# A change to a kernel

A Trainium2 kernel in raw Bass. Each change is traced through the code before it is run; then its result is given, and at the end why.

## The inputs

From the reference program:

~~~python
kernel_name = 'mk_metaformer_d4_conv_nchw256_r4_2789e0'
~~~

The reference program's inputs, by name, type and shape:

~~~text
x: float32 [4, 64, 16, 16]
L0_conv_W: float32 [64, 64]
L0_conv_b: float32 [64]
L0_ffn_Wr: float32 [64, 8]
L0_ffn_br: float32 [8]
L0_ffn_W1: float32 [8, 64, 128]
L0_ffn_b1: float32 [8, 128]
L0_ffn_W2: float32 [8, 128, 64]
L0_ffn_b2: float32 [8, 64]
L0_ffn_gamma: float32 [64]
L0_ffn_beta: float32 [64]
L1_conv_w1: float32 [64, 64, 1, 1]
L1_conv_b1: float32 [64]
L1_conv_w3: float32 [64, 64, 3, 3]
L1_conv_b3: float32 [64]
L1_conv_w5: float32 [64, 64, 5, 5]
L1_conv_b5: float32 [64]
L1_conv_wq: float32 [32, 64, 1, 1]
L1_conv_bq: float32 [32]
L1_conv_wk: float32 [32, 64, 1, 1]
L1_conv_bk: float32 [32]
L1_conv_wv: float32 [64, 64, 1, 1]
L1_conv_bv: float32 [64]
L1_conv_sigma: float32 []
L1_conv_ca_w1: float32 [4, 64, 1, 1]
L1_conv_ca_w2: float32 [64, 4, 1, 1]
L1_conv_sa_w: float32 [1, 2, 7, 7]
L1_conv_tail_w: float32 [64, 128, 1, 1]
L1_conv_tail_b: float32 [64]
L1_ffn_Wg: float32 [64, 8]
L1_ffn_bg: float32 [8]
L1_ffn_W1: float32 [8, 64, 256]
L1_ffn_b1: float32 [8, 256]
L1_ffn_W2: float32 [8, 256, 64]
L1_ffn_b2: float32 [8, 64]
L2_conv_conv_w: float32 [64, 256]
L2_conv_gamma: float32 [64]
L2_conv_beta: float32 [64]
L2_ffn_gate_w: float32 [64, 8]
L2_ffn_gate_b: float32 [8]
L2_ffn_W1: float32 [8, 64, 128]
L2_ffn_b1: float32 [8, 128]
L2_ffn_W2: float32 [8, 128, 64]
L2_ffn_b2: float32 [8, 64]
L3_conv_Wk: float32 [64, 64]
L3_conv_bk: float32 [64]
L3_conv_Wq: float32 [64, 64]
L3_conv_bq: float32 [64]
L3_conv_Wv: float32 [64, 64]
L3_conv_bv: float32 [64]
L3_conv_Wr: float32 [64, 64]
L3_conv_br: float32 [64]
L3_conv_w_dw: float32 [64, 2]
L3_ffn_gate_w: float32 [64, 8]
L3_ffn_gate_b: float32 [8]
L3_ffn_W1: float32 [8, 64, 128]
L3_ffn_b1: float32 [8, 128]
L3_ffn_W2: float32 [8, 128, 64]
L3_ffn_b2: float32 [8, 64]
~~~

## The kernel

This version passes the check below. Parts that the changes do not touch are left out, as marked.

~~~python
import math
import numpy as np
import concourse.bass as bass
from concourse import mybir
from contextlib import ExitStack
BATCH, CH, SIDE = 4, 64, 16
PIX = SIDE * SIDE
HALVES, INNER = 2, BATCH // 2
PART = HALVES * CH
PART_SCALE = 1024.0
COLS = INNER * PIX
TILES = COLS // 128
EXPERTS, TOP_K = 8, 2
HIDDEN = [128, 256, 128, 128]
PAD_SIDE = SIDE + 4
TAPS = 25
LEVELS = 3
LN_EPS = [1e-6, 1e-5, 1e-5, 1e-6, 1e-5, 1e-6, 1e-5, 1e-6, 1e-5]
# ... lines 19 to 34 left out
        at, spans[pack] = 0, {}
# ... lines 36 to 40 left out
def metaformer(nc, a):
    F32, F16, BF16 = mybir.dt.float32, mybir.dt.float16, mybir.dt.bfloat16
    ALU, ACT, AX = mybir.AluOpType, mybir.ActivationFunctionType, mybir.AxisListType.X
    mm, tr = nc.tensor.matmul, nc.tensor.transpose
    act = nc.scalar.activation
    V, G = nc.vector, nc.gpsimd
    SPANS, WIDTHS = pack_plan()
    with ExitStack() as ctx:
        def sb(name, shape, dt=F32):
            return ctx.enter_context(nc.sbuf_tensor(name, shape, dt))
        def sem(name):
            return ctx.enter_context(nc.semaphore(name))
        both = [ctx.enter_context(nc.psum_tensor(f"banks{2 * i}{2 * i + 1}", [128, 1024], F32)) for i in range(2)]
        bank = [both[i // 2][:, (i % 2) * 512:(i % 2 + 1) * 512] for i in range(4)]
# ... lines 55 to 70 left out
        gauss = sb("gauss", [128, 2 * 2 * PIX])
        squares = sb("squares", [PART, COLS])
        rstd = sb("rstd", [PART, COLS])
        normed = 3 * [sb(f"normed{k}", [PART, COLS]) for k in range(3)]
        x = [x_in] + (3 * [sb(f"x{k}", [PART, COLS]) for k in range(3)])[:8]
        split_x = [sb(f"split_x{h}", [128, COLS], F16) for h in range(HALVES)]
        padded = [sb(f"padded{h}", [128, INNER * PAD_SIDE * PAD_SIDE], F16) for h in range(HALVES)]
        hidden = [sb(f"hidden{i}", [128, 2 * COLS]) for i in range(3)]
        idle_work = sb("idle_work", [128, 512], BF16)
        last_wide = sb("last_wide", [PART, COLS])
        rest = sb("rest", [PART, COLS])
        term = [sb(f"term{i}", [PART, COLS]) for i in range(3)]
        total = sb("total", [PART, COLS])
        def P(p, name):
            o, w = SPANS[p][name]
            return pack[p][:, o:o + w]
        def chunk(t, j):
            return t[:, j * PIX:(j + 1) * PIX]
        def tile(t, i):
# ... lines 90 to 104 stand in the diff
        S = {n: sem(n) for n in names}
        block = ctx.enter_context(nc.Block())
        @block.sync
        def _(sp):
            sp.dma_start(x_in[:, :], a["x"]).then_inc(S["x_loaded"], 16)
            sp.dma_start(pack["l0"][:, :], a["pack_l0"]).then_inc(S["l0_loaded"], 16)
            sp.dma_start(stage[0][:, :], a["w1_0"]).then_inc(S["w1_loaded0"], 16)
            sp.dma_start(w2[0][:, :], a["w2_0"]).then_inc(S["w2_loaded0"], 16)
# ... lines 113 to 117 left out
            sp.dma_start(toeplitz[:, :], a["toeplitz"]).then_inc(S["toeplitz_loaded"], 16)
            sp.dma_start(pack["l2"][:, :], a["pack_l2"]).then_inc(S["l2_loaded"], 16)
            sp.dma_start(gauss[:, :], a["gauss"]).then_inc(S["gauss_loaded"], 16)
# ... lines 121 to 123 left out
            sp.dma_start(pack["l3"][:, :], a["pack_l3"]).then_inc(S["l3_loaded"], 16)
# ... lines 125 to 132 left out
        ekey, query, qtok = mixer[0], mixer[1], mixer[2:6]
# ... lines 134 to 136 left out
        l0 = {n: sb(f"l0_{n}", [128, 32]) for n in "logit shifted prob scaled shifted2 prob2 shifted3 first second".split()}
        l0_small = {n: sb(f"l0s_{n}", [128, 8]) for n in "peak sum inv load scale peak2 sum2 inv2 peak3 behind tanh half".split()}
        l0_weight = sb("l0_weight", [128, INNER * EXPERTS])
        l0_b2s = sb("l0_b2s", [128, INNER])
# ... lines 141 to 144 left out
        rt = {n: sb(f"rt_{n}", [128, 64]) for n in "logit shifted exp eq r oh1 rest oh2 mask picked weight rem less inverse".split()}
        rs_ = {n: sb(f"rts_{n}", [128, 8]) for n in "peak at peak2 sum inv".split()}
        parts = sb("parts", [128, TILES * 128], F16)
# ... lines 148 to 157 left out
        ca_in = sb("ca_in", [8, 2])
        ca = sb("ca", [128, 4 * INNER])
        sa = sb("sa", [128, COLS])
        sa_feat = sb("sa_feat", [128, 16])
        inv_z = sb("inv_z", [128, 8])
        corner_w = sb("corner_w", [128, 4 * 128])
        corner_part = sb("corner_part", [128, 3 * 128])
        z_rows = sb("z_rows", [128, 128])
# ... lines 166 to 188 stand in the diff
        ROOTS, EXPS = "abs_reciprocal_sqrt_and_small", "exp_and_others"
        NE = EXPERTS
        def grid(ap):
            return ap.rearrange("p (y x) -> p y x", x=SIDE)
        pads = [padded[h][:, :].rearrange("p (b y x) -> p b y x", b=INNER, y=PAD_SIDE) for h in range(2)]
        def spread_to(ap, n):
            g = ap.shape[1]
            return ap.unsqueeze(2).broadcast_to([ap.shape[0], g, n])
        def repeat(ap, n):
            return ap.unsqueeze(1).broadcast_to([ap.shape[0], n, ap.shape[1]])
        def g8(ap):
            return ap.rearrange("p (g e) -> p g e", e=8)
        class Steps:
            def __init__(self, eng, name):
                self.eng, self.sem, self.n = eng, S[name], 0
            def mark(self, ins):
                ins.then_inc(self.sem, 1)
                self.n += 1
                return self.n
            def link(self, ins):
                self.mark(ins)
                self.eng.wait_ge(self.sem, self.n)
# ... lines 211 to 230 left out
        def _(pe):
            def busy(n, out):
                cols = out.shape[-1]
                for _ in range(n):
                    mm(out, idle_work[:, 0:128], idle_work[:, 0:cols], start=True, stop=True)
            def center(k, j, src, ready):
                ready(j)
                mm(bank[4 + j][:, 0:PIX], P("first", "center"), chunk(src, j), start=True, stop=True)\
                    .then_inc(S["ln_centered"], 1)
            def average(k, j):
                pe.wait_ge(S["ln_squared"], 2 * k + j + 1)
# ... lines 242 to 253 left out
            def experts(l, k):
                fc, base = fc_of[l], unit_base[l]
# ... lines 256 to 269 left out
                def up_straight(u, j):
                    e, f = divmod(u, fc)
                    at = e * HIDDEN[l] + f * 128
# ... lines 273 to 280 left out
                def up_split(u):
                    e, f = divmod(u, fc)
                    at = e * HIDDEN[l] + f * 128
# ... lines 284 to 296 left out
                def spread(e):
                    at, r = e // 2 * 128, slice(64 * (e % 2), 64 * (e % 2) + 32)
# ... lines 299 to 319 left out
                def down_scaled(e):
# ... lines 321 to 324 left out
                    for j in range(INNER):
                        for h in range(HALVES):
                            at, g = h * 512 + j * PIX, 2 * j + h
# ... lines 328 to 389 left out
            for j in range(INNER):
                pe.wait_ge(S["l0_xn"], j + 1)
                for h in range(HALVES):
                    for m in range(2):
                        at = j * PIX + m * 128
# ... lines 395 to 401 left out
                    last = mm(tile(bank[(4, 7)[j]], i), tile(normed[0], i), P("l0", "W"), start=True, stop=True)
                last.then_inc(S["l0_t"], 1)
            busy(2, bank[5][:, :])
            for j in range(INNER):
                pe.wait_ge(S["l0_t_rows"], j + 1)
                pe.wait_ge(S["l0_simsq"], 2 * j + 2)
                for m in range(2):
                    for h in range(HALVES):
                        at = (2 * j + m) * 128 + 64 * h
# ... lines 411 to 446 left out
                    last = mm(tile(bank[1], i), tile(O, i), P("l1", "wv"), start=True, stop=True)
                last.then_inc(S["v_rows_ps"], 1)
            def distances(j):
# ... lines 450 to 452 left out
                for h in range(HALVES):
                    for m in range(2):
                        at = j * PIX + m * 128
# ... lines 456 to 461 left out
                    last = tr(tile(gate_ps[j], m), tile(gated, 2 * j + m), P("l0", "identity"))
                last.then_inc(S["c_tok"], 1)
            def spatial_gates(j):
                pe.wait_ge(S["toeplitz_loaded"], 16)
                pe.wait_ge(S["sa_in"], 2 * j + 2)
                for c in range(2):
                    for n in range(2):
                        for h in range(HALVES):
                            at = 8 * j + 4 * c + 2 * n + h
# ... lines 471 to 474 left out
            def attend(j, rows_=range(4)):
                pe.wait_ge(S["v_rows"], j + 1)
                pe.wait_ge(S["attn"], 2 * j + 2)
                for r in rows_:
                    for m in range(2):
                        for h in range(HALVES):
                            i = 2 * j + h
                            at = i * 512 + m * PIX + r
# ... lines 483 to 488 left out
            def tail(j):
                pairs = [("tail0", "cbam_done", cbam), ("tail1", "nonlocal_in", nonlocal_)]
# ... lines 491 to 534 left out
            tail(1)
# ... lines 536 to 538 left out
            busy(NORM_TAIL[4], bank[0][:, :])
            experts(1, 4)
            for j in range(INNER):
                pe.wait_ge(S["x_ready"], x_count(4, j))
                mm(bank[4 + j][:, 0:PIX].rearrange("p (a y w) -> p a y w", a=2, w=SIDE), P("first", "center"),
                   chunk(x[4], j).rearrange("p (y a w) -> p a y w", a=2, w=SIDE), start=True, stop=True)\
                    .then_inc(S["ln_centered"], 1)
            averages(5)
            pe.wait_ge(S["l2_loaded"], 16)
            pe.wait_ge(S["corner_w"], 7)
            y_ps = (bank[0][:, 0:PIX], bank[2][:, 0:PIX])
            corners = normed[5][:, :].rearrange("p (a n b) -> p a b n", a=2, b=2)
            in_rows = normed[5][:, :].rearrange("p (a j y w) -> p j y a w", a=2, j=INNER, w=SIDE)
            by_row = lambda out: out.rearrange("p (y a w) -> p y a w", a=2, w=SIDE)
            pe.wait_ge(S["ln_out"], 2 * 5 + 1)
            mm(by_row(y_ps[0]), P("l2", "w0"), in_rows[:, 0], start=True, stop=False)
            pe.wait_ge(S["ln_out"], 2 * 5 + 2)
            for c in range(4):
                last = mm(bank[1][:, 0:128], corners[:, c // 2, c % 2], corner_w[:, c * 128:(c + 1) * 128],
                          start=c == 0, stop=c == 3)
            last.then_inc(S["z_ps"], 1)
            mm(by_row(y_ps[1]), P("l2", "w0"), in_rows[:, 1], start=True, stop=False)
            pe.wait_ge(S["z_rows"], 1)
            for j in range(INNER):
                r = slice(64 * j, 64 * j + 64)
                mm(y_ps[j], z_rows[r, :], P("l2", "up")[r, :], start=False, stop=True).then_inc(S["y_ps"], 1)
            busy(6, bank[3][:, :])
            pe.wait_ge(S["bn_stats"], 1)
            mm(bank[4][:, 0:2], P("l2", "pair_mean"), bn[:, 6:8], start=True, stop=True).then_inc(S["bn_ps"], 1)
            busy(11, bank[3][:, :])
            norm(6, x[5], x_ready(5))
            experts(2, 6)
# ... lines 571 to 647 stand in the diff
        def _(sc):
            sc.dma_start(pack["first"][:, :], a["pack_first"]).then_inc(S["first_loaded"], 16)
            nc.scalar.preload_act_table_set(ROOTS)
            st = Steps(sc, "act_chain")
            def square(k, j):
                sc.wait_ge(S["ln_centered"], 2 * k + j + 1)
                act(chunk(squares, j), bank[4 + j][:, 0:PIX], ACT.Square).then_inc(S["ln_squared"], 1)
            def inverse_deviation(k, j):
                sc.wait_ge(S["ln_variance"], 2 * k + j + 1)
                act(chunk(rstd, j), bank[6 + j][:, 0:PIX], ACT.Abs_reciprocal_sqrt,
                    bias=P("first", "eps6" if LN_EPS[k] == 1e-6 else "eps5")).then_inc(S["ln_rstd"], 1)
# ... lines 659 to 663 left out
            def split(k, l):
                sc.wait_ge(S["ln_out"], 2 * k + 1)
                act(chunk(split_x[0], 0)[0:64, :], chunk(normed[k], 0)[0:64, :], ACT.Copy).then_inc(S["split_act"], 1)
                nc.scalar.preload_act_table_set("gelu_and_others")
            def tanh_half(out, in_):
                return act(out, in_, ACT.Tanh, scale=0.5)
            def experts(l, between):
                fc, base = fc_of[l], unit_base[l]
                for u in range(NE * fc):
                    e, f = divmod(u, fc)
                    if u >= 3:
                        sc.wait_ge(S["moe_y"], base + u - 2)
                    sc.wait_ge(S["moe_hidden"], base + u + 1)
                    act(hidden[u % 3][:, :], both[u % 2][:, :], ACT.Gelu,
                        bias=P(f"l{l}", "e_b1")[:, e * fc + f:e * fc + f + 1]).then_inc(S["moe_gelu"], 1)
# ... lines 679 to 681 left out
                    if u and u % fc == 0 and e < (NE - 2 if l else L0_KEPT):
                        sc.wait_ge(S["moe_y"], base + u)
                        act(y_sb[e], bank[4 + e % 2][:, :], ACT.Identity, bias=P(f"l{l}", "e_b2")[:, e:e + 1])\
# ... lines 685 to 687 left out
                if l:
                    sc.wait_ge(S["moe_wide"], NE * l)
                    act(last_wide[:, :], bank[7][:, :], ACT.Copy).then_inc(S["last_wide"], 1)
                nc.scalar.preload_act_table_set(ROOTS)
            def route_exp(l):
                def step(u):
                    if u == 0:
                        sc.wait_ge(S["route_shift"], l)
                        tanh_half(rt["exp"][:, :], rt["shifted"][:, :]).then_inc(S["route_exp"], 1)
                return step
            sc.wait_ge(S["first_loaded"], 16)
            for j in range(INNER):
                square(0, j)
            for j in range(INNER):
                sc.wait_ge(S["l0_q"], j + 1)
# ... lines 703 to 706 left out
            for i in range(BATCH):
                sc.wait_ge(S["l0_sim"], i + 1)
                act(relu_sim[:, i * 512:(i + 1) * 512], bank[i][:, :], ACT.Relu).then_inc(S["l0_relu"], 1)
            sc.wait_ge(S["w1_loaded0"], 16)
            act(w1_hi[0][:, :], stage[0][:, :], ACT.Copy).then_inc(S["w1_split0"], 1)
            norm(1)
            split(1, 0)
            def image_routing(u):
# ... lines 715 to 719 left out
                elif u == 3:
                    sc.wait_ge(S["l0_exp_in"], 3)
                    tanh_half(l0_small["tanh"][:, 0:4], l0_small["behind"][:, 0:4]).then_inc(S["l0_exp"], 1)
                elif u == 5:
                    sc.wait_ge(S["l0_b2s"], 2)
                    for j in range(INNER):
                        act(chunk(term[0], j), chunk(normed[1], j), ACT.Identity, bias=l0_b2s[:, j:j + 1])\
                            .then_inc(S["l0_base"], 1)
# ... lines 728 to 732 left out
            for j in range(INNER):
                if j:
                    inverse_deviation(3, 1)
                sc.wait_ge(S["ln_out"], 2 * 3 + j + 1)
                for h in range(HALVES):
                    act(pads[h][64 * h:64 * h + 64, j, 2:2 + SIDE, 2:2 + SIDE],
                        grid(chunk(normed[3], j)[64 * h:64 * h + 64, :]), ACT.Copy).then_inc(S["v_hi"], 1)
            nc.scalar.preload_act_table_set(EXPS)
            sc.wait_ge(S["pool_setup"], SETUP)
            def similarities(j):
                sc.wait_ge(S["neg_scale"], 1)
                marks = []
                for i in (2 * j, 2 * j + 1):
                    sc.wait_ge(S["dist"], i + 1)
                    cut = slice(i * 512, (i + 1) * 512)
                    marks.append(st.mark(act(simil[:, cut], bank[4 + i][:, :], ACT.Exp, scale=neg_scale[:, 0:1])))
                for i in (2 * j, 2 * j + 1):
                    cut = slice(i * 512, (i + 1) * 512)
                    sc.wait_ge(st.sem, marks[i - 2 * j])
                    act(attn[:, cut], simil[:, cut], ACT.Exp, bias=P("first", "minus_one")).then_inc(S["attn"], 1)
            def gate_pixels(j):
                sc.wait_ge(S["sa_ps"], j + 1)
                tanh_half(chunk(sa, j), gate_ps[j][:, 0:PIX]).then_inc(S["sa_map"], 1)
            for j in range(INNER):
                sc.wait_ge(S["conv_done"], j + 1)
                act(chunk(O, j), conv_ps[j][:, 0:PIX], ACT.Identity, bias=conv_b[:, 0:1],
                    accum_out=stats[:, 2 * j:2 * j + 1]).then_inc(S["conv_out"], 1)
                sc.wait_ge(S["qk_done"], j + 1)
                act(chunk(QK, j), qk_ps[j][:, 0:PIX], ACT.Identity, bias=P("l1", "qk_b")).then_inc(S["qk_sb"], 1)
                sc.wait_ge(S["qk_sb"], j + 1)
                for h in range(HALVES):
# ... lines 764 to 767 left out
                    if h == 0:
                        sc.wait_ge(S["ca_s"], j + 1)
# ... lines 770 to 776 left out
            split(4, 1)
            experts(1, route_exp(1))
            norm(5)
            sc.wait_ge(S["bn_var"], 1)
            act(bn[:, 13:14], bn[:, 11:12], ACT.Abs_reciprocal_sqrt, bias=P("first", "eps5")).then_inc(S["bn_rstd"], 1)
            sc.wait_ge(S["bn_ab"], 2)
            act(chunk(bn_relu, 1), bank[2][:, 0:PIX], ACT.Relu, bias=bn[:, 16:17], scale=bn[:, 14:15])\
                .then_inc(S["bn_out"], 1)
            norm(6)
# ... lines 786 to 818 stand in the diff
            act(query[:, :], bank[1][:, :], ACT.Copy).then_inc(S["qc_sb"], 1)
            nc.scalar.preload_act_table_set(ROOTS)
            norm(8)
            split(8, 3)
            experts(3, route_exp(3))
        @block.vector
        def _(ve):
            st = Steps(ve, "dve_chain")
            TT, TS, STT = V.tensor_tensor, V.tensor_scalar, V.scalar_tensor_tensor
            def rmax(out, in_):
                return V.tensor_reduce(out, in_, AX, ALU.max)
            def rsum(out, in_):
                return V.tensor_reduce(out, in_, AX, ALU.add)
            def norm_chunk(k, j):
                ve.wait_ge(S["ln_rstd"], 2 * k + j + 1)
                TT(chunk(normed[k], j), bank[4 + j][:, 0:PIX], chunk(rstd, j), ALU.mult).then_inc(S["ln_out"], 1)
# ... lines 835 to 837 left out
            def split_low(k, l, j):
                for h in ((0, 1), (1, 0))[j]:
                    if (j, h) == (0, 0):
                        ve.wait_ge(S["split_act"], l + 1)
                    else:
                        ve.wait_ge(S["split_pool"], 3 * l + 1 + (j and 2 - h))
                    here, other = slice(64 * h, 64 * h + 64), slice(64 - 64 * h, 128 - 64 * h)
                    TT(chunk(split_x[h], j)[other, :], chunk(normed[k], j)[here, :], chunk(split_x[h], j)[here, :],
                       ALU.subtract).then_inc(S["split_lo"], 1)
            def first_at_peak(below, n, rank, out):
                c = lambda name: rt[name][:, 0:n]
                s = lambda name: rs_[name][:, 0:n // 8]
                st.link(STT(c("r"), below, 0.0, rank[:, 0:n], ALU.is_equal, ALU.mult))
                st.link(rmax(s("at"), g8(c("r"))))
                st.link(TT(g8(out), g8(c("r")), spread_to(s("at"), 8), ALU.is_equal))
            def without_first(values, n):
                st.link(STT(rt["rest"][:, 0:n], rt["oh1"][:, 0:n], -3e38, values, ALU.mult, ALU.add))
                st.link(rmax(rs_["peak2"][:, 0:n // 8], g8(rt["rest"][:, 0:n])))
            def exp_of(t, n):
                st.link(TS(rt["less"][:, 0:n], t, -1.0, 1.0, ALU.mult, ALU.add))
                st.link(V.reciprocal(rt["inverse"][:, 0:n], rt["less"][:, 0:n]))
                st.link(STT(t, t, 1.0, rt["inverse"][:, 0:n], ALU.add, ALU.mult))
# ... lines 860 to 899 left out
            def experts(l):
                base, k, terms = unit_base[l] + NE * fc_of[l], NE * (l - 1), (NE - 1) * l
# ... lines 902 to 950 left out
            def squared(i):
                ve.wait_ge(S["l0_relu"], i + 1)
                cut = slice(i * 512, (i + 1) * 512)
# ... lines 954 to 967 left out
            for j in range(INNER):
                ve.wait_ge(S["ln_rstd"], 2 * 1 + j + 1)
                STT(chunk(normed[1], j), bank[4 + j][:, 0:PIX], 1.0, chunk(rstd, j), ALU.mult, ALU.mult,
                    accum_out=usum[:, j:j + 1]).then_inc(S["ln_out"], 1)
# ... lines 972 to 1089 left out
            def token_features(j):
# ... lines 1091 to 1094 left out
                ve.wait_ge(st.sem, summed)
                TS(sa_feat[:, 8 * j:8 * j + 4], sa_feat[:, 8 * j:8 * j + 4], 1.0 / CH, None, ALU.mult)\
                    .then_inc(S["sa_in"], 1)
            def gate_both(j):
                ve.wait_ge(S["sa_map"], j + 1)
                STT(chunk(cbam, j), chunk(sa, j), 1.0, chunk(gated, j), ALU.add, ALU.mult).then_inc(S["cbam_done"], 1)
# ... lines 1101 to 1108 left out
            def add_input(j):
                ve.wait_ge(S["tail"], j + 1)
# ... lines 1111 to 1127 left out
            by_corner_row = normed[5][:, :].rearrange("p (a j n) -> p j a n", a=2, j=INNER)
            halves = lambda t: t.rearrange("p (a n) -> p a n", a=2)
            for j in range(INNER):
                ve.wait_ge(S["ln_rstd"], 2 * 5 + j + 1)
                TT(by_corner_row[:, j], halves(bank[4 + j][:, 0:PIX]), halves(chunk(rstd, j)), ALU.mult)\
                    .then_inc(S["ln_out"], 1)
            y_ps = (bank[0][:, 0:PIX], bank[2][:, 0:PIX])
            ve.wait_ge(S["z_ps"], 1)
            V.tensor_copy(z_rows[:, :], bank[1][:, 0:128]).then_inc(S["z_rows"], 1)
            for j in range(INNER):
                ve.wait_ge(S["y_ps"], j + 1)
                counted = st.mark(V.bn_stats(bn_parts[:, 6 * j:6 * j + 6], y_ps[j]))
            ve.wait_ge(st.sem, counted)
            V.bn_aggr(bn[:, 6:8], bn_parts[:, :]).then_inc(S["bn_stats"], 1)
            ve.wait_ge(S["bn_ps"], 1)
            ve.wait_ge(S["bn_stats"], 1)
            st.link(TT(bn[:, 10:11], bn[:, 6:7], bank[4][:, 0:1], ALU.subtract))
            STT(bn[:, 11:12], bn[:, 10:11], bn[:, 10:11], bank[4][:, 1:2], ALU.mult, ALU.add).then_inc(S["bn_var"], 1)
            st.link(TS(bn[:, 15:16], bank[4][:, 0:1], -1.0, None, ALU.mult))
            ve.wait_ge(S["l2_loaded"], 16)
            ve.wait_ge(S["bn_rstd"], 1)
            TT(bn[:, 14:15], bn[:, 13:14], P("l2", "gamma"), ALU.mult).then_inc(S["bn_ab"], 1)
            ve.wait_ge(S["bn_ab"], 1)
            STT(bn[:, 16:17], bn[:, 15:16], bn[:, 14:15], P("l2", "beta"), ALU.mult, ALU.add).then_inc(S["bn_ab"], 1)
            ve.wait_ge(S["bn_ab"], 2)
            st.link(TS(chunk(bn_relu, 0), y_ps[0], bn[:, 14:15], bn[:, 16:17], ALU.mult, ALU.add))
            STT(chunk(x[5], 0), chunk(bn_relu, 0), 0.0, chunk(x[4], 0), ALU.max, ALU.add).then_inc(S["x_ready"], 1)
            ve.wait_ge(S["bn_out"], 1)
            TT(chunk(x[5], 1), chunk(bn_relu, 1), chunk(x[4], 1), ALU.add).then_inc(S["x_ready"], 1)
            norm(6)
            route(6, 2)
# ... lines 1159 to 1216 stand in the diff
                st.mark(TT(g64(att_exp[:, j * 192:(j + 1) * 192]), g64(att_exp[:, j * 192:(j + 1) * 192]),
                           repeat(P("l3", "dw1_row"), 3), ALU.mult))
                st.link(V.reciprocal(att_inv[:, c], att_z[:, c]))
                mine = mix_sum[:, j * 64:(j + 1) * 64]
                for v in range(3):
# ... lines 1222 to 1234 stand in the diff
            experts(3)
        @block.gpsimd
        def _(po):
            po.dma_start(pack["l1"][:, :], a["pack_l1"]).then_inc(S["l1_loaded"], 16)
            po.dma_start(select[:, :], a["select"]).then_inc(S["small_loaded"], 16)
            po.dma_start(ident16[:, :], a["identity16"]).then_inc(S["small_loaded"], 16)
            po.dma_start(ca2[:, :], a["ca2"]).then_inc(S["small_loaded"], 16)
            setup = Steps(po, "pool_setup")
            G.memset(ones[:, :], 1.0).then_inc(S["ones_set"], 1)
            for h in range(HALVES):
                G.memset(padded[h][:, :], 0.0).then_inc(S["borders_zero"], 1)
                po.wait_ge(S["borders_zero"], h + 1)
            for h in range(HALVES):
# ... lines 1248 to 1255 stand in the diff
            setup.link(G.tensor_tensor(conv_b[:, :], sig2[:, :], P("l1", "cb5"), ALU.add))
            setup.link(G.tensor_scalar(P("l1", "tail0"), P("l1", "tail0"), 0.5, None, ALU.mult))
            po.wait_ge(S["conv_loaded"], 48)
            taps = conv5[:, :].rearrange("p (y x o) -> p y x o", y=5, x=5)
            t3 = conv3[:, :].rearrange("p (y x o) -> p y x o", y=3, x=3)
            for y in range(3):
                G.tensor_tensor(taps[:, 1 + y, 1:4, :], taps[:, 1 + y, 1:4, :], t3[:, y, :, :], ALU.add)\
                    .then_inc(S["pool_chain"], 1)
            po.wait_ge(S["pool_chain"], 4)
            G.tensor_tensor(taps[:, 2, 2, :], taps[:, 2, 2, :], conv1[:, :], ALU.add).then_inc(S["pool_chain"], 1)
            po.wait_ge(S["pool_chain"], 5)
            G.tensor_copy(conv_hi[:, :], conv5[:, :]).then_inc(S["conv_split"], 1)
            w = [P("l2", f"w{i + 1}") for i in range(3)]
            part = [corner_part[:, i * 128:(i + 1) * 128] for i in range(3)]
            corner = [corner_w[:, i * 128:(i + 1) * 128] for i in range(4)]
            def corner_parts():
                po.wait_ge(S["l2_loaded"], 16)
                G.tensor_tensor(part[0], w[0], w[1], ALU.add).then_inc(S["corner_w"], 1)
                G.tensor_tensor(part[1], w[0], w[1], ALU.subtract).then_inc(S["corner_w"], 1)
                G.tensor_tensor(part[2], w[1], w[0], ALU.subtract).then_inc(S["corner_w"], 1)
            def corners_01():
                po.wait_ge(S["corner_w"], 3)
                G.tensor_tensor(corner[0], part[0], w[2], ALU.add).then_inc(S["corner_w"], 1)
                G.tensor_tensor(corner[1], part[1], w[2], ALU.subtract).then_inc(S["corner_w"], 1)
            def corners_23():
                G.tensor_tensor(corner[2], part[2], w[2], ALU.subtract).then_inc(S["corner_w"], 1)
                G.tensor_tensor(corner[3], w[2], part[0], ALU.subtract).then_inc(S["corner_w"], 1)
            def gated_recall():
                po.wait_ge(S["l3_loaded"], 16)
                G.tensor_tensor(bias_out[:, :], P("l3", "br"), P("l3", "dw0"), ALU.mult).then_inc(S["pool_setup"], 1)
                G.tensor_tensor(wr_scaled[:, :], P("l3", "wr"), P("l3", "dw0_row"), ALU.mult)\
                    .then_inc(S["pool_setup"], 1)
            def split(k, l):
                for j, h in ((0, 1), (1, 1), (1, 0)):
                    po.wait_ge(S["ln_out"], 2 * k + j + 1)
                    r = slice(64 * h, 64 * h + 64)
                    G.tensor_copy(chunk(split_x[h], j)[r, :], chunk(normed[k], j)[r, :]).then_inc(S["split_pool"], 1)
            def split_low(k, l):
                po.wait_ge(S["split_pool"], 3 * l + 3)
                for h in (1, 0):
                    here, other = slice(64 * h, 64 * h + 64), slice(64 - 64 * h, 128 - 64 * h)
                    G.tensor_tensor(chunk(split_x[h], 1)[other, :], chunk(normed[k], 1)[here, :],
                                    chunk(split_x[h], 1)[here, :], ALU.subtract).then_inc(S["split_lo"], 1)
            def scale_w2():
                po.wait_ge(S["l0_weight"], 1)
                po.wait_ge(S["w2_loaded0"], 16)
                for e in (L0_KEPT + 2, L0_KEPT + 3):
                    scaled_w2(G, e).then_inc(S["l0_w2s_pool"], 1)
# ... lines 1304 to 1313 left out
            po.wait_ge(S["conv_split"], 1)
# ... lines 1315 to 1321 left out
            g64 = lambda t: t.rearrange("p (g c) -> p g c", c=64)
# ... lines 1323 to 1343 left out
def _gauss_levels():
    maps, low = [], np.eye(PIX)
    for i in range(LEVELS - 1):
# ... lines 1347 to 1361 left out
        low = nxt
    both = np.concatenate([m.T for m in maps], axis=1).astype(np.float32)
# ... lines 1364 to 1370 left out
    both = np.einsum("ay,bx->abyx", line, line).reshape(PIX // 4, PIX) * 0.5
    return _stacked_rows(both.astype(np.float32))
def kernel(**inputs):
# ... lines 1374 to 1390 left out
    tail = v["L1_conv_tail_w"][:, :, 0, 0]
# ... lines 1392 to 1439 left out
    at = np.arange(SIDE)[:, None] - np.arange(SIDE)[None, :] + 15
# ... lines 1441 to 1453 left out
~~~

## The check

Each version is built for the chip and then run in the instruction-level simulator with its race detector on. The run must end, and the outputs must be finite and agree with the reference within bounds. A version can fail by a data race, a semaphore race, a deadlock, NaN or inf, wrong values, a read of memory that it has not written, or a refusal by the build. The simulator fills memory that was never written with NaN and refuses most reads of bytes that still belong to an earlier tile. The race detector takes semaphore waits and drains, with what follows from them, as order. Queue order serves between TensorE's matmuls and transposes, except in the row-tile case below; on another engine it does not order a compute instruction's write after an earlier compute instruction's read, whatever the distance. It also counts as data races, when nothing orders them, two engines on one PSUM bank and 32-partition quadrant, reads included; two matmuls from different row tiles of one tiling mode into one bank and quadrant; and two Pool instructions in which different Q7 cores both read or both write the same 16 partitions, the cores being counted from each operand's start partition. A wait on an engine's compute instruction covers its earlier compute instructions. Most reads of SBUF or PSUM bytes last written under another tensor's name are refused, padding included.

## Change 1, to the kernel above

~~~diff
--- before.py
+++ after.py
@@ -90,15 +90,15 @@
             return t[:, i * 128:(i + 1) * 128]
         names = """act_chain ao_ps att_exp att_in att_ps attn bn_ab bn_out bn_ps bn_rstd bn_stats bn_var
             borders_zero c_tok ca_e ca_h ca_in ca_r ca_s ca_top cbam_done conv_done conv_loaded
-            conv_out conv_split corner_w ctx_ps ctx_sb dist dve_chain e_key e_lev field_bias final_ps
-            first_loaded gated_c gauss_loaded idle_work_zero k_ps l0_exp l0_exp_in l0_first l0_base l0_b2s l0_loaded l0_mixed
+            conv_out conv_split corner_w ctx_ps ctx_sb dist dve_chain e_key e_lev0 e_lev e_tok_ps field_bias final_ps
+            first_loaded gated_c gauss_loaded idle_work_zero k_ps key_peak l0_exp l0_exp_in l0_first l0_base l0_b2s l0_loaded l0_mixed
             l0_q l0_relu l0_rn l0_sim l0_simsq l0_t l0_t_rows l0_term l0_w2s l0_w2s_pool l0_weight l0_xn
-            l1_loaded l2_loaded l3_loaded lap_ps lap_sb last_wide ln_centered ln_out ln_rstd ln_squared
+            l1_loaded l2_loaded l3_loaded lap_bias lap_ps lap_sb lap_tok_ps last_wide ln_centered ln_out ln_rstd ln_squared
             ln_variance mix_ps mix_w moe_gelu moe_hidden moe_term moe_total moe_wide moe_y
             moe_y_first moe_y_sb neg_scale nonlocal_in ones_set out_stored pool_chain pool_setup q_exp q_in q_inv
             q_max q_ps q_sb qc_ps qc_sb qk_done qk_lin qk_sb qk_sq route_exp route_logits route_logits0
             route_parts routed route_rows route_shift route_transposed sa_in sa_map sa_ps small_loaded
-            split_act split_lo split_pool tail toeplitz_loaded tok_a tok_d tok_ps v3_ps v3_rows
+            split_act split_lo split_pool tail toeplitz_loaded tok_e tok_e0 tok_ek tok_l e0_ps ek_ps v3_ps v3_rows
             v_hi v_lo v_rows v_rows_ps vtok vtok_ps w1_loaded0 w1_loaded1 w1_loaded2 w1_loaded3
             w1_split0 w1_split1 w1_split2 w1_split3 w2_loaded0 w2_loaded1 w2_loaded2 w2_loaded3 x_loaded
             x_ready y_ps z_ps z_rows""".split()
@@ -166,23 +166,24 @@
         bn = sb("bn", [128, 24])
         bn_parts = sb("bn_parts", [128, 2 * 6])
         fbias = sb("fbias", [128, 8])
-        peak = sb("peak", [128, 8])
+        key_peak = sb("key_peak", [128, 2])
         Z = sb("Z", [128, 8])
         iZ = sb("iZ", [128, 8])
         spare = [buf[:, i * COLS:(i + 1) * COLS] for buf in hidden for i in range(2)]
-        elev, lap = spare[0:3], spare[3:5]
+        elev0, elev, lap = spare[0], spare[1:3], spare[3:5]
         spare = [buf[:, i * COLS:(i + 1) * COLS] for buf in (relu_sim, sq_sim) for i in range(4)]
         y_sb = spare
-        tok = dict(zip("v l1 l2 ek e0 e1 e2 value".split(), spare))
+        tok = dict(zip("v ek e0 value".split(), spare))
+        tok_e, tok_l = spare[4:6], spare[6:8]
         qs = sb("qs", [128, 24])
-        ctx_bd = sb("ctx_bd", [128, 256])
-        mix_bd = sb("mix_bd", [128, 256])
+        context = sb("context", [128, 128])
+        mix = sb("mix", [128, 128])
         att_exp = sb("att_exp", [128, 6 * 64])
         att_peak, att_bias, att_z, att_inv = (sb(f"att_{n}", [128, 6]) for n in "peak bias z inv".split())
         mix_sum = sb("mix_sum", [128, 128])
         wr_scaled = sb("wr_scaled", [128, 64])
         bias_out = sb("bias_out", [128, 1])
-        SETUP = 9
+        SETUP = 7
         L0_KEPT = 4
         w2_scaled = [buf[:, i * 256:(i + 1) * 256] for buf in (rest, last_wide) for i in range(2)]
         l0_image = l0["logit"]
@@ -571,77 +572,103 @@
             norm(7, x[6], x_ready(6))
             U = normed[7]
             pe.wait_ge(S["l3_loaded"], 16)
-            pe.wait_ge(S["gauss_loaded"], 16)
-            pe.wait_ge(S["ln_out"], 16)
-            for i in range(TILES):
-                last = tr(tile(bank[3], i), tile(U, i), P("l0", "identity"))
-            last.then_inc(S["vtok_ps"], 1)
-            mm(bank[0][:, :], P("l3", "wk"), U[:, :], start=True, stop=True).then_inc(S["k_ps"], 1)
-            pe.wait_ge(S["vtok"], 1)
-            for j in range(INNER):
+            att_ps = (bank[7], bank[0])
+            def input_tokens(j):
+                pe.wait_ge(S["ln_out"], 2 * 7 + j + 1)
+                for n in range(2):
+                    last = tr(tile(bank[j], n), tile(U, 2 * j + n), P("l0", "identity"))
+                last.then_inc(S["vtok_ps"], 1)
+            def keys(j):
+                mm(bank[2 + j][:, 0:PIX], P("l3", "wk"), chunk(U, j), start=True, stop=True).then_inc(S["k_ps"], 1)
+            def blur(j):
+                pe.wait_ge(S["vtok"], j + 1)
                 levels = lambda t: t.rearrange("p (v n) -> p v n", v=2)
                 for n in range(2):
                     lone, shared = ((slice(0, 80), slice(176, 256))[n], slice(80, 176))
-                    for cut in ((lone, shared), (shared, lone))[n]:
-                        last = mm(levels(bank[4 + j][:, :])[:, :, cut], tile(tok["v"], 2 * j + n),
-                                  levels(gauss[:, n * 512:(n + 1) * 512])[:, :, cut],
-                                  start=n == 0 or cut == lone, stop=n == 1 or cut == lone)
+                    for part in ((lone, shared), (shared, lone))[n]:
+                        last = mm(levels(bank[4 + j][:, :])[:, :, part], tile(tok["v"], 2 * j + n),
+                                  levels(gauss[:, n * 512:(n + 1) * 512])[:, :, part],
+                                  start=n == 0 or part == lone, stop=n == 1 or part == lone)
                 last.then_inc(S["lap_ps"], 1)
-            for i in range(TILES):
-                last = mm(tile(bank[1], i), tile(U, i), P("l3", "wq"), start=True, stop=True)
-            last.then_inc(S["q_ps"], 1)
-            def to_tokens(b, src):
+            def to_tokens(b, src, done):
                 for i in range(TILES):
                     last = tr(tile(bank[b], i), tile(src, i), P("l0", "identity"))
-                last.then_inc(S["tok_ps"], 1)
+                last.then_inc(S[done], 1)
+            def attention(j):
+                for v in range(LEVELS):
+                    e, low, base = (tok["e0"], tok["v"], 2 * j) if v == 0 else (tok_e[j], tok_l[j], 2 * (v - 1))
+                    for n in range(2):
+                        for h in range(HALVES):
+                            at = (base + n) * 128 + 64 * h
+                            last = mm(att_ps[j][64 * h:64 * h + 64, v * 64:(v + 1) * 64], e[:, at:at + 64],
+                                      low[:, at:at + 64], start=n == 0, stop=n == 1)
+                last.then_inc(S["att_ps"], 1)
+            input_tokens(0)
+            keys(0)
+            input_tokens(1)
+            pe.wait_ge(S["gauss_loaded"], 16)
+            blur(0)
+            keys(1)
+            blur(1)
+            pe.wait_ge(S["e_lev0"], 2)
+            pe.wait_ge(S["vtok"], 1)
+            to_tokens(0, elev0, "e0_ps")
+            for i in range(TILES):
+                last = mm(tile(bank[6], i), tile(U, i), P("l3", "wq"), start=True, stop=True)
+            last.then_inc(S["q_ps"], 1)
+            pe.wait_ge(S["lap_sb"], 1)
+            to_tokens(1, lap[0], "lap_tok_ps")
             pe.wait_ge(S["e_lev"], 2)
-            to_tokens(6, elev[0])
+            to_tokens(4, elev[0], "e_tok_ps")
+            for i in range(TILES):
+                last = mm(tile(bank[7], i), tile(U, i), P("l3", "wv"), start=True, stop=True)
+            last.then_inc(S["v3_ps"], 1)
+            pe.wait_ge(S["lap_sb"], 2)
+            pe.wait_ge(S["e_key"], 1)
+            to_tokens(2, lap[1], "lap_tok_ps")
+            pe.wait_ge(S["e_lev"], 4)
+            to_tokens(5, elev[1], "e_tok_ps")
             pe.wait_ge(S["e_key"], 2)
-            to_tokens(0, ekey)
-            for i in range(TILES):
-                last = mm(tile(bank[2], i), tile(U, i), P("l3", "wv"), start=True, stop=True)
-            last.then_inc(S["v3_ps"], 1)
-            pe.wait_ge(S["lap_sb"], 4)
-            to_tokens(7, lap[0])
+            to_tokens(3, ekey, "ek_ps")
             pe.wait_ge(S["v3_rows"], 1)
-            to_tokens(2, lap[1])
-            pe.wait_ge(S["e_lev"], 6)
-            to_tokens(3, elev[1])
-            to_tokens(4, elev[2])
-            pe.wait_ge(S["tok_a"], 2)
+            pe.wait_ge(S["tok_e0"], 1)
+            pe.wait_ge(S["tok_l"], 1)
+            pe.wait_ge(S["tok_e"], 1)
+            attention(0)
+            pe.wait_ge(S["tok_l"], 2)
+            pe.wait_ge(S["tok_e"], 2)
+            attention(1)
+            pe.wait_ge(S["q_max"], 1)
+            pe.wait_ge(S["tok_ek"], 1)
             for j in range(INNER):
                 for n in range(2):
                     for h in range(HALVES):
                         at = (2 * j + n) * 128 + 64 * h
-                        last = mm(bank[5][64 * h:64 * h + 64, j * 64:(j + 1) * 64], tok["value"][:, at:at + 64],
+                        last = mm(bank[6][64 * h:64 * h + 64, j * 64:(j + 1) * 64], tok["value"][:, at:at + 64],
                                   tok["ek"][:, at:at + 64], start=n == 0, stop=n == 1)
             last.then_inc(S["ctx_ps"], 1)
-            pe.wait_ge(S["tok_a"], 4)
-            pe.wait_ge(S["tok_d"], 2)
-            for j in range(INNER):
-                for v, (en, ln) in enumerate((("e0", "v"), ("e1", "l1"), ("e2", "l2"))):
-                    for n in range(2):
-                        for h in range(HALVES):
-                            at = (2 * j + n) * 128 + 64 * h
-                            last = mm(bank[6 + j][64 * h:64 * h + 64, v * 64:(v + 1) * 64], tok[en][:, at:at + 64],
-                                      tok[ln][:, at:at + 64], start=n == 0, stop=n == 1)
-                last.then_inc(S["att_ps"], 1)
-                if j == 0:
-                    pe.wait_ge(S["ctx_sb"], 2)
-                    for b in range(INNER):
-                        last = mm(bank[0][:, b * 64:(b + 1) * 64], ctx_bd[:, b * 128:(b + 1) * 128], wr_scaled[:, :],
-                                  start=True, stop=True)
-                    last.then_inc(S["mix_ps"], 1)
+            pe.wait_ge(S["ctx_sb"], 1)
+            for j in range(INNER):
+                for h in range(HALVES):
+                    r = slice(64 * h, 64 * h + 64)
+                    last = mm(bank[6][r, j * 64:(j + 1) * 64], context[r, j * 64:(j + 1) * 64], wr_scaled[r, :],
+                              start=True, stop=True)
+            last.then_inc(S["mix_ps"], 1)
+            busy(3, bank[4][:, :])
             pe.wait_ge(S["q_sb"], 1)
             for i in range(TILES):
                 last = tr(tile(bank[1], i), tile(qtok[3], i), P("l0", "identity"))
             last.then_inc(S["qc_ps"], 1)
-            busy(8, bank[3][:, :])
+            busy(4, bank[4][:, :])
             pe.wait_ge(S["qc_sb"], 1)
             for j in range(INNER):
-                pe.wait_ge(S["mix_w"], 2 * j + 2)
-                mm(bank[1 + j][:, 0:PIX], mix_bd[:, j * 128:(j + 1) * 128], chunk(query, j), start=True, stop=True)\
-                    .then_inc(S["final_ps"], 1)
+                pe.wait_ge(S["mix_w"], j + 1)
+                for h in range(HALVES):
+                    r = slice(64 * h, 64 * h + 64)
+                    last = mm(bank[2 + j][r, 0:PIX], mix[r, j * 64:(j + 1) * 64], chunk(query, j)[r, :], start=True, stop=True)
+                last.then_inc(S["final_ps"], 1)
+                if j == 0:
+                    busy(3, bank[4][:, :])
             norm(8, x[7], x_ready(7))
             experts(3, 8)
         @block.scalar
@@ -786,33 +813,40 @@
             split(6, 2)
             experts(2, route_exp(2))
             norm(7)
+            for j in range(INNER):
+                sc.wait_ge(S["vtok_ps"], j + 1)
+                act(chunk(tok["v"], j), bank[j][:, 0:PIX], ACT.Copy).then_inc(S["vtok"], 1)
             nc.scalar.preload_act_table_set(EXPS)
-            sc.wait_ge(S["vtok_ps"], 1)
-            act(tok["v"][:, :], bank[3][:, :], ACT.Copy).then_inc(S["vtok"], 1)
+            def exp_of(out, in_, c):
+                return act(out, in_, ACT.Exp, bias=fbias[:, c:c + 1], accum_out=Z[:, c:c + 1])
+            def levels(j):
+                sc.wait_ge(S["lap_bias"], j + 1)
+                sc.wait_ge(S["lap_sb"], j + 1)
+                for v in range(2):
+                    exp_of(chunk(elev[j], v), chunk(lap[j], v), 2 + 3 * j + 1 + v).then_inc(S["e_lev"], 1)
             sc.wait_ge(S["field_bias"], 1)
             for j in range(INNER):
-                act(chunk(elev[0], j), chunk(normed[7], j), ACT.Exp, bias=fbias[:, 2 + 3 * j:3 + 3 * j],
-                    accum_out=Z[:, 2 + 3 * j:3 + 3 * j]).then_inc(S["e_lev"], 1)
-            for j in range(INNER):
-                sc.wait_ge(S["field_bias"], 2)
-                act(chunk(ekey, j), chunk(bank[0], j), ACT.Exp, bias=fbias[:, j:j + 1], accum_out=Z[:, j:j + 1])\
-                    .then_inc(S["e_key"], 1)
-            for j in range(INNER):
-                sc.wait_ge(S["field_bias"], 3 + j)
-                for v in range(2):
-                    c = 2 + 3 * j + 1 + v
-                    act(chunk(elev[1 + v], j), chunk(lap[v], j), ACT.Exp, bias=fbias[:, c:c + 1],
-                        accum_out=Z[:, c:c + 1]).then_inc(S["e_lev"], 1)
-            for n, (b, name) in enumerate(((6, "e0"), (0, "ek"), (3, "e1"), (4, "e2"))):
-                sc.wait_ge(S["tok_ps"], (1, 2, 5, 6)[n])
-                act(tok[name][:, :], bank[b][:, :], ACT.Copy).then_inc(S["tok_a"], 1)
+                exp_of(chunk(elev0, j), chunk(normed[7], j), 2 + 3 * j).then_inc(S["e_lev0"], 1)
+            levels(0)
+            sc.wait_ge(S["e0_ps"], 1)
+            act(tok["e0"][:, :], bank[0][:, :], ACT.Copy).then_inc(S["tok_e0"], 1)
+            sc.wait_ge(S["field_bias"], 2)
+            exp_of(chunk(ekey, 0), bank[2][:, 0:PIX], 0).then_inc(S["e_key"], 1)
+            levels(1)
+            sc.wait_ge(S["e_tok_ps"], 1)
+            act(tok_e[0][:, :], bank[4][:, :], ACT.Copy).then_inc(S["tok_e"], 1)
+            exp_of(chunk(ekey, 1), bank[3][:, 0:PIX], 1).then_inc(S["e_key"], 1)
             sc.wait_ge(S["q_in"], 1)
             act(qtok[2][:, :], qtok[1][:, :], ACT.Exp).then_inc(S["q_exp"], 1)
+            sc.wait_ge(S["e_tok_ps"], 2)
+            act(tok_e[1][:, :], bank[5][:, :], ACT.Copy).then_inc(S["tok_e"], 1)
+            sc.wait_ge(S["ek_ps"], 1)
+            act(tok["ek"][:, :], bank[3][:, :], ACT.Copy).then_inc(S["tok_ek"], 1)
             for j in range(INNER):
                 sc.wait_ge(S["att_in"], j + 1)
                 for v in range(3):
                     c = 3 * j + v
-                    act(att_exp[:, c * 64:(c + 1) * 64], bank[6 + j][:, v * 64:(v + 1) * 64], ACT.Exp,
+                    act(att_exp[:, c * 64:(c + 1) * 64], (bank[7], bank[0])[j][:, v * 64:(v + 1) * 64], ACT.Exp,
                         scale=iZ[:, 2 + c:3 + c], bias=att_bias[:, c:c + 1], accum_out=att_z[:, c:c + 1])\
                         .then_inc(S["att_exp"], 1)
             sc.wait_ge(S["qc_ps"], 1)
@@ -1159,58 +1193,57 @@
             experts(2)
             norm(7)
             pairs = lambda t: t.rearrange("p (b n) -> p b n", b=INNER)
-            pk = lambda c: peak[:, c:c + 3 * (INNER - 1) + 1:3]
-            ve.wait_ge(S["ln_out"], 16)
-            st.link(rmax(pk(2), pairs(normed[7][:, :])))
-            TS(fbias[:, 2:2 + 4:3], pk(2), -1.0, None, ALU.mult).then_inc(S["field_bias"], 1)
-            ve.wait_ge(S["l3_loaded"], 16)
-            ve.wait_ge(S["k_ps"], 1)
-            st.link(rmax(peak[:, 0:2], pairs(bank[0][:, :])))
-            st.link(TS(peak[:, 0:2], peak[:, 0:2], P("l3", "bk"), None, ALU.add))
-            STT(fbias[:, 0:2], peak[:, 0:2], -1.0, P("l3", "bk").broadcast_to([128, 2]), ALU.mult, ALU.add)\
-                .then_inc(S["field_bias"], 1)
-            for j in range(INNER):
+            g64 = lambda t: t.rearrange("p (g c) -> p g c", c=64)
+            def minus_peak(out, in_):
+                return V.tensor_reduce(out, in_, AX, ALU.max, negate=True)
+            def key_peaks(j):
+                ve.wait_ge(S["k_ps"], j + 1)
+                minus_peak(key_peak[:, j:j + 1], bank[2 + j][:, 0:PIX]).then_inc(S["key_peak"], 1)
+            def details(j):
                 ve.wait_ge(S["lap_ps"], j + 1)
                 c = 2 + 3 * j + 1
-                st.mark(rmax(peak[:, c:c + 2], pairs(bank[4 + j][:, :])))
-                for v in range(2):
-                    V.tensor_copy(chunk(lap[v], j), chunk(bank[4 + j], v)).then_inc(S["lap_sb"], 1)
-                ve.wait_ge(st.sem, st.n)
-                ve.wait_ge(S["lap_sb"], 2 * j + 2)
-                TS(fbias[:, c:c + 2], peak[:, c:c + 2], -1.0, None, ALU.mult).then_inc(S["field_bias"], 1)
+                minus_peak(fbias[:, c:c + 2], pairs(bank[4 + j][:, :])).then_inc(S["lap_bias"], 1)
+                V.tensor_copy(lap[j], bank[4 + j][:, :]).then_inc(S["lap_sb"], 1)
+            ve.wait_ge(S["ln_out"], 16)
+            minus_peak(fbias[:, 2:2 + 4:3], pairs(normed[7][:, :])).then_inc(S["field_bias"], 1)
+            ve.wait_ge(S["l3_loaded"], 16)
+            key_peaks(0)
+            details(0)
+            key_peaks(1)
+            ve.wait_ge(S["key_peak"], 2)
+            STT(fbias[:, 0:2], key_peak[:, :], P("l3", "bk"), P("l3", "bk").broadcast_to([128, 2]), ALU.subtract, ALU.add)\
+                .then_inc(S["field_bias"], 1)
+            details(1)
             ve.wait_ge(S["q_ps"], 1)
-            g64 = lambda t: t.rearrange("p (g c) -> p g c", c=64)
-            q_added = st.mark(TT(g64(qtok[0][:, :]), g64(bank[1][:, :]), repeat(P("l3", "bq_row"), 8), ALU.add))
-            ve.wait_ge(S["v3_ps"], 1)
-            TT(g64(tok["value"][:, :]), g64(bank[2][:, :]), repeat(P("l3", "bv_row"), 8), ALU.add).then_inc(S["v3_rows"], 1)
+            q_added = st.mark(TT(g64(qtok[0][:, :]), g64(bank[6][:, :]), repeat(P("l3", "bq_row"), 8), ALU.add))
             ve.wait_ge(st.sem, q_added)
             rmax(qs[:, 0:8], g64(qtok[0][:, :])).then_inc(S["q_max"], 1)
-            for n, (b, name) in enumerate(((7, "l1"), (2, "l2"))):
-                ve.wait_ge(S["tok_ps"], 3 + n)
-                V.tensor_copy(tok[name][:, :], bank[b][:, :]).then_inc(S["tok_d"], 1)
-            ve.wait_ge(S["pool_setup"], SETUP + 2)
-            ve.wait_ge(S["ctx_ps"], 1)
-            for h in range(HALVES):
-                r = slice(64 * h, 64 * h + 64)
-                by_pair = ctx_bd[r, 0:256].rearrange("p (b c) -> p b c", b=2)[:, :, 64 * h:64 * h + 64]
-                V.tensor_copy(by_pair, bank[5][r, 0:128].rearrange("p (b c) -> p b c", b=2)).then_inc(S["ctx_sb"], 1)
+            ve.wait_ge(S["lap_tok_ps"], 1)
+            V.tensor_copy(tok_l[0], bank[1][:, :]).then_inc(S["tok_l"], 1)
+            ve.wait_ge(S["v3_ps"], 1)
+            TT(g64(tok["value"][:, :]), g64(bank[7][:, :]), repeat(P("l3", "bv_row"), 8), ALU.add).then_inc(S["v3_rows"], 1)
+            ve.wait_ge(S["lap_tok_ps"], 2)
+            V.tensor_copy(tok_l[1], bank[2][:, :]).then_inc(S["tok_l"], 1)
             ve.wait_ge(S["e_key"], 2)
-            ve.wait_ge(S["e_lev"], 6)
+            ve.wait_ge(S["e_lev0"], 2)
+            ve.wait_ge(S["e_lev"], 4)
             st.link(V.reciprocal(iZ[:, :], Z[:, :]))
+            def attention_peaks(j):
+                c = slice(3 * j, 3 * j + 3)
+                ve.wait_ge(S["att_ps"], j + 1)
+                st.link(rmax(att_peak[:, c], g64((bank[7], bank[0])[j][:, 0:192])))
+                STT(att_bias[:, c], att_peak[:, c], -1.0, iZ[:, 2 + 3 * j:5 + 3 * j], ALU.mult, ALU.mult)\
+                    .then_inc(S["att_in"], 1)
+            attention_peaks(0)
+            attention_peaks(1)
             ve.wait_ge(S["q_exp"], 1)
             st.link(rsum(qs[:, 8:16], g64(qtok[2][:, :])))
             V.reciprocal(qs[:, 16:24], qs[:, 8:16]).then_inc(S["q_inv"], 1)
-            for j in range(INNER):
-                c = slice(3 * j, 3 * j + 3)
-                ve.wait_ge(S["att_ps"], j + 1)
-                st.link(rmax(att_peak[:, c], g64(bank[6 + j][:, 0:192])))
-                STT(att_bias[:, c], att_peak[:, c], -1.0, iZ[:, 2 + 3 * j:5 + 3 * j], ALU.mult, ALU.mult)\
-                    .then_inc(S["att_in"], 1)
-                if j == 0:
-                    ve.wait_ge(S["mix_ps"], 1)
-                    for b in range(INNER):
-                        st.mark(TS(mix_sum[:, b * 64:(b + 1) * 64], bank[0][:, b * 64:(b + 1) * 64], iZ[:, b:b + 1], None,
-                                   ALU.mult))
+            ve.wait_ge(S["pool_setup"], SETUP + 2)
+            ve.wait_ge(S["ctx_ps"], 1)
+            V.tensor_copy(context[:, :], bank[6][:, 0:128]).then_inc(S["ctx_sb"], 1)
+            ve.wait_ge(S["mix_ps"], 1)
+            st.link(TT(g64(mix_sum[:, :]), g64(bank[6][:, 0:128]), spread_to(iZ[:, 0:2], 64), ALU.mult))
             for j in range(INNER):
                 c = slice(3 * j, 3 * j + 3)
                 ve.wait_ge(S["att_exp"], 3 * j + 3)
@@ -1222,13 +1255,10 @@
                     e, inv = att_exp[:, (3 * j + v) * 64:(3 * j + v + 1) * 64], att_inv[:, 3 * j + v:3 * j + v + 1]
                     if v < 2:
                         st.link(STT(mine, e, inv, mine, ALU.mult, ALU.add))
-                for h in range(HALVES):
-                    r = slice(64 * h, 64 * h + 64)
-                    STT(mix_bd[r, j * 128 + 64 * h:j * 128 + 64 * h + 64], e[r, :], inv[r, :], mine[r, :],
-                        ALU.mult, ALU.add).then_inc(S["mix_w"], 1)
+                STT(mix[:, j * 64:(j + 1) * 64], e, inv, mine, ALU.mult, ALU.add).then_inc(S["mix_w"], 1)
             for j in range(INNER):
                 ve.wait_ge(S["final_ps"], j + 1)
-                STT(chunk(x[7], j), bank[1 + j][:, 0:PIX], bias_out[:, 0:1], chunk(x[6], j), ALU.add, ALU.add)\
+                STT(chunk(x[7], j), bank[2 + j][:, 0:PIX], bias_out[:, 0:1], chunk(x[6], j), ALU.add, ALU.add)\
                     .then_inc(S["x_ready"], 1)
             norm(8)
             route(8, 3)
@@ -1248,8 +1278,6 @@
                 setup.link(G.memset(R[h][64:96, :], 1.0))
                 setup.link(G.memset(L[h][32:64, :], 1.0))
             setup.link(G.memset(v_rows[:, :].rearrange("p (g c) -> p g c", c=65)[:, :, 64:65], 1.0))
-            setup.link(G.memset(ctx_bd[:, :], 0.0))
-            setup.link(G.memset(mix_bd[:, :], 0.0))
             po.wait_ge(S["l1_loaded"], 16)
             G.tensor_tensor(sig2[:, :], P("l1", "cb1"), P("l1", "cb3"), ALU.add).then_inc(S["pool_chain"], 1)
             po.wait_ge(S["pool_chain"], 1)
~~~

### Trace

1. Hunks in order.
 - Names: adds `e_lev0`, `e_tok_ps`, `key_peak`, `lap_bias`, `lap_tok_ps`, `tok_e`, `tok_e0`, `tok_ek`, `tok_l`, `e0_ps`, `ek_ps`; drops `tok_a`, `tok_d`, `tok_ps`.
 - Buffers: `key_peak` for `peak`; `elev0`, `elev`, `lap`, `tok`, `tok_e`, `tok_l` re-cut; `context` and `mix` (128 columns) for `ctx_bd` and `mix_bd` (256); `SETUP` 9 to 7.
 - TensorE level-3 block: per-image tokens, keys and blur, new banks, half-row `context` and `mix` matmuls.
 - ScalarE: two `vtok` copies, reordered exps, attention read from banks 7 and 0.
 - VectorE: negated reductions, `details(j)`, new token copies, one context copy.
 - VectorE end: one `mix` write per image, final read from `bank[2 + j]`.
 - Pool: two memsets gone.

2. Setup count. The memsets of `ctx_bd` and `mix_bd` were two `setup.link` calls, so 9 becomes 7, and `link` counts for itself. The two increments of `gated_recall` bring `SETUP + 2` = 9. Are the zeros still needed? `context` is written by `V.tensor_copy(context[:, :], bank[6][:, 0:128])`, all 128x128. `mix` gets columns 0:64 and 64:128 on all partitions. No unwritten byte is read. The semaphores grow by 8; the names come to roughly 150 against the 256 on the core, of which some are reserved. SBUF shrinks.

3. Slots. `elev0` is spare 0 of `hidden`, `elev` 1 and 2, `lap` 3 and 4: disjoint. In the other list `v ek e0 value` are 0 to 3, `tok_e` 4 and 5, `tok_l` 6 and 7: disjoint. Could old `y_sb` reads still run? First writes follow `vtok_ps`, `lap_ps`, `v3_ps` or later PE work, all after PE's wait on `ln_out` 15 or 16, which VectorE increments after `experts(2)`. That also orders VectorE's own write after its earlier read. Closed.

4. Tokens, keys, blur. `input_tokens(0)` waits `ln_out` 15 and fills bank 0 columns 0:256; image 1 waits 16 and fills bank 1. ScalarE copies each after `vtok_ps` j+1. `blur(0)` waits `vtok` 1 and reads tiles 0 and 1; bank 4 was last read by `norm_chunk(7,0)`, behind `ln_out` 15. `blur(1)` uses bank 5, behind 16. Keys go to banks 2 and 3. The start flags are as before: in `n == 1` the shared part accumulates before the lone part's `start`. Closed.

5. Biases. `minus_peak` gives -max through `negate=True`, taken as negating the result; no printed line settles that argument's handling. The key bias was -(max+bk)+bk; it is now (-max-bk)+bk, the same value. VectorE waits `key_peak` 2 first. `levels(j)` waits `lap_bias` j+1 and `lap_sb` j+1; columns are 3,4 and 6,7. Columns 2 and 5 come under `field_bias` 1, columns 0 and 1 under 2. `Z` columns 0 to 7 are all written: `e_key` 2, `e_lev0` 2, `e_lev` 4 precede `reciprocal`.

6. Bank reuse, PE in order.
 - Bank 0, `elev0`: `vtok` 1 and `e_lev0` 2 cover ScalarE's read.
 - Bank 6, `q_ps`: the norm's ScalarE read lies behind `ln_out` 16.
 - Bank 1, `lap[0]`: `e_lev0` 2 follows the second `vtok` copy on ScalarE.
 - Bank 4, `elev[0]`: `e_lev` 2 needs `lap_sb` 1, after both VectorE reads.
 - Bank 7, `v3_ps`: behind `ln_out` 16.
 - Bank 2, `lap[1]`: `e_key` 1 covers ScalarE, `lap_sb` 2 covers `key_peaks(0)`.
 - Bank 5, `elev[1]`: `lap_sb` 2.
 - Bank 3, `ekey`: `e_key` 2 and `lap_sb` 2, the latter after `key_peaks(1)`.
 - Bank 7, `attention(0)`: `v3_rows` 1. Bank 0, `attention(1)`: `tok_e0` 1.
 - Bank 6, context: `q_max` 1 follows the read that made `qtok[0]`.
 - Bank 4, `busy`: `tok_e` 1. Bank 1, `qc`: `tok_l` 1. Banks 2 and 3, final: `tok_l` 2 and `tok_ek` 1.
 VectorE and ScalarE do not meet on banks 2 and 3, since the key exps wait `field_bias` 2. On banks 7 and 0, ScalarE waits `att_in` j+1, after the `rmax` of that bank.

7. Layout. `lap[j]` holds level v in chunk v-1, so token tile 2(v-1)+n is image j, level v; `elev[j]` agrees, and `base` is `2 * (v - 1)`. For v=0 tiles 2j+n come from `e0` and `v`. Same products as before.

8. Half-row matmuls. `mm(bank[6][r, ...], context[r, ...], wr_scaled[r, :])` has row tiles at 0 and 64. Do two row tiles share a bank and quadrant? h=0 writes partitions 0:64 and h=1 writes 64:128, so quadrants differ; the Trainium skill's PSUM page says collisions go by bank and quadrant. Each half is the old diagonal block: sum over v of ctx[v,k] times wr[v,o]. The earlier full-row context matmul wrote the same bytes; `ctx_sb` 1, a VectorE read after `ctx_ps`, orders them. For the final matmuls, `tok_l` 2 and `tok_ek` 1 do the same for banks 2 and 3. The increment sits on the h=1 matmul; the TensorE page says matmuls complete in program order, so h=0 is covered. `wr_scaled` is ordered through VectorE's wait on `SETUP + 2` before `ctx_sb`.

9. Mixing. `spread_to(iZ[:, 0:2], 64)` gives 1/Z per partition and image, as the two scalar multiplies did, with one PSUM input. `link` orders the later `mine` updates. `mix_w` rises once per image; PE waits j+1.

10. Cycle? ScalarE: `levels(0)`, `e0_ps`, `field_bias` 2, `levels(1)`, `e_tok_ps` 1, `q_in`, `e_tok_ps` 2, `ek_ps`, `att_in`, `qc_ps`. PE reaches `e_tok_ps` 1 needing only `e_lev` 2; `e_key` 1 precedes ScalarE's wait on it. `q_in` comes from Pool lines left out; their evident input `q_max` follows `q_ps`, and no PE wait needed for it depends on `q_exp`. VectorE waits `att_ps` before `q_exp`; PE reaches `attention(1)` without `q_inv`. `ctx_sb` follows `q_inv`, and PE's context needs neither. No cycle in the printed lines.

11. Handover to `norm(8)`. VectorE reads bank 3 for image 1 while image 0 is already `x_ready`. A filler matmul on bank 3 inside `norm` before the second `ready` would collide; those lines are left out. The printed level-2 centres both run before `averages(5)`, which suggests both `x_ready` waits come first. Banks 0 and 7 were read by ScalarE before `x_ready`; bank 4 saw only `busy`.

12. Weighing. No fault stands. The riskiest new access is the half-row `mix` product overwriting the context in bank 6, closed by `pe.wait_ge(S["ctx_sb"], 1)` and the disjoint quadrants. Residual doubt lies in the unprinted `norm` fillers and Pool lines. The forecast is a pass.

Verdict before the run: it passes the check (chance of passing: 85 in 100).

### Result

The version passed the check. It also gave the right result on a Trainium2 chip.

## Why change 1 passed

A near version failed with a data race:

~~~text
PsumBankConflict: PSUM bank conflict (core 0): Activation READ(bank4) and the earlier DVE READ(bank4) both use PSUM bank 4, partitions 0-31, and nothing orders them: the earlier instruction is DVE instruction #237 and engine Activation is only synchronized with DVE instructions through #236.
Prior Instruction I-2056 : DVE TensorCopy out=[dt.float32@hidden1_set+512:[[1024, 128], [1, 512]]] in=[dt.float32@bank4_set:[[512, 128], [1, 512]]]  update:S[lap_sb]++1
[cut]
~~~

From that version to this one:

~~~diff
--- before.py
+++ after.py
@@ -822,6 +822,7 @@
             def levels(j):
                 sc.wait_ge(S["lap_bias"], j + 1)
+                sc.wait_ge(S["lap_sb"], j + 1)
                 for v in range(2):
-                    exp_of(chunk(elev[j], v), chunk(bank[4 + j], v), 2 + 3 * j + 1 + v).then_inc(S["e_lev"], 1)
+                    exp_of(chunk(elev[j], v), chunk(lap[j], v), 2 + 3 * j + 1 + v).then_inc(S["e_lev"], 1)
             sc.wait_ge(S["field_bias"], 1)
             for j in range(INNER):
~~~

The place that could most easily have broken is ScalarE's reading of the blur results while VectorE is still using banks 4 and 5. In `details(j)` VectorE reads `bank[4 + j]` twice: `minus_peak`, which increments `lap_bias`, then `V.tensor_copy(lap[j], bank[4 + j][:, :])`, which increments `lap_sb`.

The near version's `levels(j)` waited only for `lap_bias` and ran its exps on `chunk(bank[4 + j], v)`. The message names exactly that: an Activation READ of bank4 against DVE instruction #237, the TensorCopy that updates `lap_sb`, with Activation synchronised only through #236, which by the code is the reduction before it.

This version adds `sc.wait_ge(S["lap_sb"], j + 1)` and reads `chunk(lap[j], v)`. The exps therefore take the finished SBUF copy and do not touch the bank. The wait also orders that copy's write before the exps read it.

The deciding rule is that two engines on one PSUM bank and 32-partition quadrant collide, reads included. The check states it, and the Trainium skill's PSUM page measures ScalarE-read with VectorE-read raising the error. The later ScalarE read of bank 4, `act(tok_e[0][:, :], bank[4][:, :], ACT.Copy)`, waits for `e_tok_ps` 1, which PE posts after `e_lev` 2, hence after `lap_sb` 1.

The trace in hindsight. The forecast was right. Step 5 holds the deciding line, "`levels(j)` waits `lap_bias` j+1 and `lap_sb` j+1", though it treats it as bias bookkeeping; step 6 uses `lap_sb` to free banks 4 and 5. Neither says that the exps read `lap[j]` so that ScalarE stays off VectorE's bank, and step 12 names the bank 6 product as riskiest instead.

Step 2's "The semaphores grow by 8" holds on a recount: the diff adds 11 names and drops 3 (`tok_a`, `tok_d`, `tok_ps`).

Steps 10 and 11 rested on left-out Pool and `norm` lines, and step 5 on `negate=True`; the pass settles these doubts for this version in the simulator, and the chip run gave the right result.

To carry over. When a change lets ScalarE start after the first of two VectorE reads of a PSUM bank, check that it either waits for the last read or takes its data from an SBUF copy whose semaphore it waits on.
